# A change to a kernel

A Trainium2 kernel in Tile for eight cores. Each change is traced through the code before it is run; then its result is given, and at the end why.

## The inputs

From the reference program:

~~~python
kernel_name = 'mk_hybrid_d1_jaxref_r8_871ede'
~~~

The reference program's inputs, by name, type and shape, before any split over the cores:

~~~text
L0_attn_a_x: bfloat16 [16, 512, 128]
L0_attn_a_W: bfloat16 [384, 128]
L0_attn_a_b: bfloat16 [384]
L0_attn_b_Wqkv: bfloat16 [384, 128]
L0_attn_b_bqkv: bfloat16 [384]
L0_attn_b_Wout: bfloat16 [128, 128]
L0_attn_b_bout: bfloat16 [128]
L0_attn_b_proj: bfloat16 [16, 8, 64]
L0_ffn_router: bfloat16 [128, 8]
L0_ffn_experts_gate: bfloat16 [8, 128, 64]
L0_ffn_experts_up: bfloat16 [8, 128, 64]
L0_ffn_experts_down: bfloat16 [8, 64, 128]
L0_ffn_shared_gate: bfloat16 [128, 128]
L0_ffn_shared_up: bfloat16 [128, 128]
L0_ffn_shared_down: bfloat16 [128, 128]
~~~

## The kernel

This version passes the check below.

~~~python
from concourse import bass, mybir
F32 = mybir.dt.float32
BF16 = mybir.dt.bfloat16
AF = mybir.ActivationFunctionType
ALU = mybir.AluOpType
AX = mybir.AxisListType
EPS = 1e-5
DELTA = 1e-6
SP, PE, ACT, DVE, POOL, LINK, DQ, CTL = "SP", "PE", "ACT", "DVE", "POOL", "LINK", "DQ", "CTL"
LAT = {CTL: 0.0, SP: 2000.0, LINK: 2000.0, DQ: 0.0, PE: 100.0, ACT: 150.0, DVE: 90.0, POOL: 110.0}
SILU_F, CSB_F, CSB_G, AWACT = (3,), (), (0, 1, 2, 3), (0, 1, 2, 3)
PBUFS = 18
PRIO = {'F1': 598300.0, 'F3': 342800.0, 'F0': 163500.0, 'G1': 17900.0, 'B2': -48900.0, 'Q0': 262100.0, 'B0': 298700.0, 'S': -226500.0, 'A00': -187900.0, 'B3': -171500.0, 'Q1': -226600.0, 'B1': 158000.0, 'F2': 1800.0, 'A03': -97100.0, 'G2': -309800.0, 'A13': 267800.0, 'A10': 73200.0, 'G3': -112000.0, 'G0': 58800.0, 'O3': 91600.0, 'O2': -192700.0, 'A01': -80300.0, 'O1': 264600.0, 'A02': -231300.0, 'O0': -82100.0, 'A11': -45800.0, 'A12': 201000.0}
def input_shard_spec():
    return {"L0_attn_a_x": (("core_a", "core_b", "hbm"), None, None)}
class Buf:
    count = 0
    def __init__(self, pool, shape, dtype, tag, bufs):
        self.pool, self.shape, self.dtype, self.tag, self.bufs = pool, shape, dtype, tag, bufs
        self.real, self.users, self.left, self.free_at = None, 0, 0, 0.0
    @property
    def t(self):
        if self.real is None:
            self.real = self.pool.tile(self.shape, self.dtype, name=f"{self.tag}_t", tag=self.tag, bufs=self.bufs)
        return self.real
class Op:
    def __init__(self, idx, eng, dur, fn, bias):
        self.idx, self.eng, self.dur, self.fn, self.bias = idx, eng, dur, fn, bias
        self.preds, self.succs, self.bufs = set(), [], []
        self.end, self.rank, self.missing = 0.0, 0.0, 0
class Program:
    def __init__(self):
        self.ops, self.writers, self.readers, self.task = [], {}, {}, ""
    def op(self, eng, dur, fn, r=(), w=(), bias=0.0, after=()):
        o = Op(len(self.ops), eng, dur, fn, bias)
        o.task = self.task
        for k in r:
            o.preds.update(self.writers.get(k, ()))
            self.readers.setdefault(k, []).append(o)
        for k in w:
            o.preds.update(self.readers.get(k, ()))
            o.preds.update(self.writers.get(k, ()))
            self.writers[k] = [o]
            self.readers[k] = []
        o.preds.update(after)
        o.preds.discard(o)
        for k in list(r) + list(w):
            b = k[0] if isinstance(k, tuple) else k
            if isinstance(b, Buf) and b not in o.bufs:
                o.bufs.append(b)
                b.users += 1
        self.ops.append(o)
        return o
    def schedule(self, prio):
        for o in self.ops:
            o.missing, o.succs = len(o.preds), []
            for b in o.bufs:
                b.left, b.free_at = b.users, 0.0
        for o in self.ops:
            for p in o.preds:
                p.succs.append(o)
        for o in reversed(self.ops):
            o.rank = o.dur + o.bias + max([LAT[o.eng] + s.rank for s in o.succs], default=0.0)
        for o in self.ops:
            o.prio = o.rank + prio.get(o.task, 0.0)
        free = {e: 0.0 for e in LAT}
        ready = {e: [] for e in LAT}
        slots, opened = {}, set()
        def push(o):
            o.dep = 0.0
            for p in o.preds:
                o.dep = max(o.dep, p.end + (LAT[p.eng] if p.eng != o.eng else 55.0))
            ready[o.eng].append(o)
        def start(o):
            t = max(free[o.eng], o.dep)
            need = {}
            for b in o.bufs:
                if b not in opened:
                    need[b.tag] = need.get(b.tag, 0) + 1
                    s = slots.setdefault(b.tag, [0.0] * b.bufs)
                    if len(s) < need[b.tag]:
                        return None
                    t = max(t, sorted(s)[need[b.tag] - 1])
            return t
        for o in self.ops:
            if not o.missing:
                push(o)
        order = []
        while len(order) < len(self.ops):
            best = None
            for e, lst in ready.items():
                cand = [(start(o), o) for o in lst]
                cand = [(t, o) for t, o in cand if t is not None]
                if not cand:
                    continue
                t0 = min(t for t, _ in cand)
                t, o = max(((t, o) for t, o in cand if t <= t0 + 30.0), key=lambda x: (x[1].prio, -x[1].idx))
                if best is None or t < best[0]:
                    best = (t, o)
            assert best is not None, "no operation can start"
            t, o = best
            for b in o.bufs:
                if b not in opened:
                    opened.add(b)
                    s = slots[b.tag]
                    s.remove(min(s))
            o.end = t + o.dur
            free[o.eng] = t + (60.0 if o.eng == SP else o.dur)
            if o.eng == CTL:
                for e in (SP, PE, ACT, DVE, POOL):
                    free[e] = max(free[e], t) + o.dur
            ready[o.eng].remove(o)
            for s in o.succs:
                s.missing -= 1
                if not s.missing:
                    push(s)
            for b in o.bufs:
                b.left -= 1
                b.free_at = max(b.free_at, o.end + LAT[o.eng])
                if not b.left:
                    slots[b.tag].append(b.free_at)
            order.append(o)
        self.length = max(o.end for o in order)
        return order
    def emit(self, prio):
        for o in self.schedule(prio):
            o.fn()
class Net:
    def __init__(self, tc, ins, pools):
        self.tc, self.nc, self.ins = tc, tc.nc, {k: v[:] for k, v in ins.items()}
        self.const, self.work, self.small, self.big, self.sm = pools
        self.p = Program()
        self.expops = []
        self.rv = self.flag = None
        self.cc = self.out = None
        self.every = [None] * 4
        self.lastS = self.lastaw = None
    def ps(self, shape, dtype=F32):
        return Buf(self.sm, shape, dtype, "sm", 4)
    def pb(self, shape, dtype=F32):
        return Buf(self.big, shape, dtype, "big", 2)
    def wk(self, tag, shape, dtype=BF16, bufs=3):
        return Buf(self.work, shape, dtype, tag, bufs)
    def sl(self, tag, shape, dtype=F32, bufs=4):
        return Buf(self.small, shape, dtype, tag, bufs)
    def mm(self, cols, fn, r, w, **k):
        return self.p.op(PE, cols * 0.55 + 20, fn, r, w, **k)
    def act(self, cols, fn, r, w, **k):
        return self.p.op(ACT, cols * 0.833 + 60, fn, r, w, **k)
    def dve(self, cols, fn, r, w, **k):
        return self.p.op(DVE, cols * 1.04 + 68, fn, r, w, **k)
    def pool(self, dur, fn, r, w, **k):
        return self.p.op(POOL, dur, fn, r, w, **k)
    def dma(self, fn, r, w, **k):
        return self.p.op(SP, 50.0, fn, r, w, **k)
    def ct(self, name, shape, dtype=BF16):
        return self.const.tile(shape, dtype, name=name)
    def setup(self):
        nc, ins = self.nc, self.ins
        self.xb = self.ct("xb", [128, 2, 4, 128])
        xr = ins["L0_attn_a_x"].flatten_outer_dims().rearrange("(n p) c -> p n c", p=128)
        def load(name, shape, src, bias=0.0):
            t = self.ct(name, shape)
            self.dma(lambda: nc.sync.dma_start(out=t[:], in_=src), [], [name], bias=bias)
            return t
        self.dma(lambda: nc.sync.dma_start(out=self.xb[:, 0], in_=xr[:, 0:4, :]), [], ["xb0"], bias=90000.0)
        wa = load("wa", [128, 3, 128], ins["L0_attn_a_W"].rearrange("(n p) c -> p n c", p=128), 85000.0)
        ba = load("ba", [128, 3], ins["L0_attn_a_b"].rearrange("(n p) -> p n", p=128), 84000.0)
        self.dma(lambda: nc.sync.dma_start(out=self.xb[:, 1], in_=xr[:, 4:8, :]), [], ["xb1"], bias=80000.0)
        wb = load("wb", [128, 3, 128], ins["L0_attn_b_Wqkv"].rearrange("(n p) c -> p n c", p=128))
        bb = load("bb", [128, 3], ins["L0_attn_b_bqkv"].rearrange("(n p) -> p n", p=128))
        self.router = load("router", [128, 8], ins["L0_ffn_router"])
        self.wg = load("wg", [128, 8, 64], ins["L0_ffn_experts_gate"].rearrange("e h d -> h e d"))
        self.wu = load("wu", [128, 8, 64], ins["L0_ffn_experts_up"].rearrange("e h d -> h e d"))
        wd0 = self.wd0 = load("wd0", [128, 4, 128], ins["L0_ffn_experts_down"].flatten_outer_dims().rearrange("(n p) c -> p n c", p=128))
        self.sg = load("sg", [128, 128], ins["L0_ffn_shared_gate"])
        self.su = load("su", [128, 128], ins["L0_ffn_shared_up"])
        sd0 = self.sd0 = load("sd0", [128, 128], ins["L0_ffn_shared_down"])
        wo = load("wo", [128, 128], ins["L0_attn_b_Wout"])
        self.bout = load("bout", [1, 128], ins["L0_attn_b_bout"].unsqueeze(0))
        pj = load("pj", [128, 64], ins["L0_attn_b_proj"].flatten_outer_dims())
        g = nc.gpsimd
        self.ident = self.ct("ident", [128, 128])
        def f():
            g.memset(self.ident[:], 0.0)
            g.affine_select(
                out=self.ident[:], in_=self.ident[:], pattern=[[1, 128]], compare_op=ALU.not_equal,
                fill=1.0, base=0, channel_multiplier=-1,
            )
        self.pool(370, f, [], ["ident"])
        self.mhalf = self.ct("mhalf", [128, 4], F32)
        self.pool(30, lambda: g.memset(self.mhalf[:], -0.5), [], ["mhalf"])
        mask16 = self.ct("mask16", [128, 16], F32)
        def f():
            g.memset(mask16[:], 1.0)
            g.affine_select(
                out=mask16[:], in_=mask16[:], pattern=[[-8, 16]], compare_op=ALU.is_ge, fill=0.0, base=0, channel_multiplier=1
            )
            g.affine_select(
                out=mask16[:], in_=mask16[:], pattern=[[8, 16]], compare_op=ALU.is_ge, fill=0.0, base=7, channel_multiplier=-1
            )
        self.pool(400, f, [], ["mask16"])
        self.maskm = self.ct("maskm", [128, 4], F32)
        self.dve(16, lambda: nc.vector.tensor_reduce(
            out=self.maskm[:], in_=mask16[:].rearrange("p (j m) -> p m j", m=4), axis=AX.X, op=ALU.add
        ), ["mask16"], ["maskm"])
        self.tri = self.ct("tri", [128, 128])
        def f():
            g.memset(self.tri[:], 1.0)
            g.affine_select(
                out=self.tri[:], in_=self.tri[:], pattern=[[1, 128]], compare_op=ALU.is_ge, fill=0.0, base=0, channel_multiplier=-1
            )
        self.pool(370, f, [], ["tri"])
        self.ones1 = self.ct("ones1", [1, 128])
        self.bd = self.ct("bd", [128, 2, 9], F32)
        def f():
            g.memset(self.ones1[:], 1.0)
            g.memset(self.bd[:], 0.0)
            g.memset(self.bd[0:64, 0, :], 1.0)
            g.memset(self.bd[64:128, 1, :], 1.0)
        self.pool(120, f, [], ["ones1", "bd"])
        def aug(w, wn, b, bn, name):
            wm = self.ct(name, [128, 3, 128])
            for n in range(3):
                self.dve(127, lambda n=n: nc.vector.tensor_scalar(
                    out=wm[:, n, 0:127], in0=w[:, n, 0:127], scalar1=w[:, n, 127:128], scalar2=None, op0=ALU.subtract
                ), [wn], [(name, n)])
            self.dve(3, lambda: nc.vector.tensor_copy(out=wm[:, :, 127], in_=b[:]), [bn], [(name, "b")])
            return wm
        self.guard_flag(wa, ba)
        wam = aug(wa, "wa", ba, "ba", "wam")
        wbm = aug(wb, "wb", bb, "bb", "wbm")
        pt = self.ps([128, 384], BF16)
        self.mm(384, lambda: [
            nc.tensor.transpose(out=pt.t[:, n * 128 : (n + 1) * 128], in_=wam[:, n, :], identity=self.ident[:])
            for n in range(3)
        ], [("wam", 0), ("wam", 1), ("wam", 2), ("wam", "b"), "ident"], [pt])
        self.wqa = self.ct("wqa", [128, 2, 128])
        self.wka = self.ct("wka", [128, 2, 128])
        def f():
            g.memset(self.wqa[:], 0.0)
            g.memset(self.wka[:], 0.0)
            v = self.wka[:].rearrange("p n (r c) -> p (n r) c", c=32)[:, :, 16:18]
            g.affine_select(
                out=v, in_=v, pattern=[[0, 8], [0, 2]], compare_op=ALU.is_ge, fill=1.0, base=126, channel_multiplier=-1
            )
        self.pool(700, f, [], ["wqa", "wka"], bias=90000.0)
        for n, (t, nm) in enumerate(((self.wqa, "wqa"), (self.wka, "wka"))):
            self.dve(128, lambda n=n, t=t: nc.vector.tensor_copy(
                out=t[:].rearrange("p n (r c) -> p (n r) c", c=32)[:, :, 0:16],
                in_=pt.t[:, n * 128 : n * 128 + 128].rearrange("p (r c) -> p r c", c=16),
            ), [pt, nm], [nm])
        self.wva = self.ct("wva", [128, 128])
        self.dve(128, lambda: nc.vector.tensor_copy(out=self.wva[:], in_=pt.t[:, 256:384]), [pt], ["wva"])
        self.wvb = self.ct("wvb", [128, 128])
        self.woT = self.ct("woT", [128, 128])
        pt2 = self.ps([128, 256], BF16)
        self.mm(256, lambda: [
            nc.tensor.transpose(out=pt2.t[:, 0:128], in_=wbm[:, 2, :], identity=self.ident[:]),
            nc.tensor.transpose(out=pt2.t[:, 128:256], in_=wo[:], identity=self.ident[:]),
        ], [("wbm", 2), ("wbm", "b"), "wo", "ident"], [pt2])
        self.dve(128, lambda: nc.vector.tensor_copy(out=self.wvb[:], in_=pt2.t[:, 0:128]), [pt2], ["wvb"])
        self.dve(128, lambda: nc.vector.tensor_copy(out=self.woT[:], in_=pt2.t[:, 128:256]), [pt2], ["woT"])
        self.wdn = self.ct("wdn", [128, 4, 128])
        self.sdn = self.ct("sdn", [128, 128])
        self.pool(1450, lambda: g.tensor_scalar(out=self.wdn[:], in0=wd0[:], scalar1=0.5, scalar2=None, op0=ALU.mult), ["wd0"], ["wdn"])
        self.pool(490, lambda: g.tensor_scalar(out=self.sdn[:], in0=sd0[:], scalar1=0.5, scalar2=None, op0=ALU.mult), ["sd0"], ["sdn"])
        pbd = self.ct("pbd", [128, 16, 64])
        self.dve(1024, lambda: nc.vector.tensor_tensor(
            out=pbd[:], in0=pj[:].unsqueeze(1).to_broadcast([128, 16, 64]),
            in1=mask16[:].unsqueeze(2).to_broadcast([128, 16, 64]), op=ALU.mult,
        ), ["pj", "mask16"], ["pbd"])
        self.wqk = self.ct("wqk", [128, 2, 1024])
        for n in range(2):
            pw = self.pb([128, 1024])
            self.mm(1024, lambda n=n, pw=pw: [
                nc.tensor.matmul(
                    pw.t[:, hf * 512 : hf * 512 + 512], lhsT=wbm[:, n, :],
                    rhs=pbd[:, 8 * hf : 8 * hf + 8, :], start=True, stop=True,
                ) for hf in range(2)
            ], [("wbm", n), ("wbm", "b"), "pbd"], [pw])
            self.act(1024, lambda n=n, pw=pw: nc.scalar.copy(out=self.wqk[:, n, :], in_=pw.t[:]), [pw], [("wqk", n)])
        self.cT, self.ci = [self.ct(f"cT{n}", [128, 256]) for n in range(3)], 0
        self.sel = self.ct("sel", [128, 4, 128])
        def f():
            g.memset(self.sel[:], 1.0)
            for base, cm, st in ((0, -64, 1), (63, 64, -1)):
                g.affine_select(
                    out=self.sel[:], in_=self.sel[:], pattern=[[128 * st, 4], [st, 128]], compare_op=ALU.is_ge, fill=0.0,
                    base=base, channel_multiplier=cm,
                )
        self.pool(1700, f, [], ["sel"])
        self.pool(720, lambda: [g.memset(t[:], 0.0) for t in self.cT], [], ["cT0", "cT1", "cT2"])
        self.x1 = self.ct("x1", [128, 2, 4, 128], F32)
        self.x2 = self.ct("x2", [128, 2, 4, 128], F32)
        self.x3 = self.ct("x3", [128, 2, 4, 128], F32)
        self.y = self.ct("y", [128, 4, 2, 128])
        self.va = [self.ct(f"va{b}", [128, 4, 16, 9]) for b in range(2)]
        self.vb = [self.ct(f"vb{b}", [128, 2, 16, 9]) for b in range(2)]
        self.pool(560, lambda: [g.memset(t[:, :, :, 8:9], 1.0) for t in self.va], [], ["va0", "va1"])
        self.pool(280, lambda: [g.memset(t[:, :, :, 8:9], 1.0) for t in self.vb], [], ["vb0", "vb1"])
        self.kT, self.qe, self.state = [None] * 2, [None] * 2, [None] * 2
    def ln(self, x, keys, nb, augmented, tag, on_dve=False):
        nc = self.nc
        st = self.sl("st" + tag, [128, nb, 6])
        mv = self.sl("mv" + tag, [128, nb, 2])
        ve = self.sl("ve" + tag, [128, nb])
        rs = self.sl("rs" + tag, [128, nb])
        nm = self.sl("nm" + tag, [128, nb])
        xn = self.wk("xn" + tag, [128, nb, 128])
        pt = self.ps([128, nb * 128], BF16)
        xt = self.wk("xt" + tag, [128, nb * 128])
        for b in range(nb):
            self.dve(128, lambda b=b: nc.vector.bn_stats(out=st.t[:, b, :], in_=x(b)), [keys[b]], [(st, b)])
        for b in range(nb):
            self.dve(8, lambda b=b: nc.vector.bn_aggr(out=mv.t[:, b, :], in_=st.t[:, b, :]), [(st, b)], [(mv, b)])
        mvs = [(mv, b) for b in range(nb)]
        self.dve(2, lambda: nc.vector.tensor_scalar(out=ve.t[:], in0=mv.t[:, :, 1], scalar1=EPS, scalar2=None, op0=ALU.add), mvs, [ve])
        self.pool(710, lambda: nc.gpsimd.tensor_tensor(out=rs.t[:], in0=ve.t[:], in1=self.mhalf[:, 0:nb], op=ALU.pow), [ve, "mhalf"], [rs])
        self.dve(2, lambda: nc.vector.scalar_tensor_tensor(
            out=nm.t[:], in0=mv.t[:, :, 0], scalar=-1.0, in1=rs.t[:], op0=ALU.mult, op1=ALU.mult
        ), mvs + [rs], [nm])
        w = 127 if augmented else 128
        eng = nc.vector if on_dve else nc.gpsimd
        def f(b):
            if augmented:
                eng.memset(xn.t[:, b, 127:128], 1.0)
            eng.tensor_scalar(
                out=xn.t[:, b, 0:w], in0=x(b)[:, 0:w], scalar1=rs.t[:, b : b + 1], scalar2=nm.t[:, b : b + 1],
                op0=ALU.mult, op1=ALU.add,
            )
        for b in range(nb):
            self.p.op(DVE if on_dve else POOL, 250 if on_dve else 440, lambda b=b: f(b), [keys[b], rs, nm], [(xn, b)])
        for b in range(nb):
            self.mm(128, lambda b=b: nc.tensor.transpose(
                out=pt.t[:, b * 128 : (b + 1) * 128], in_=xn.t[:, b, :], identity=self.ident[:]
            ), [(xn, b), "ident"], [(pt, b)])
        self.dve(nb * 64, lambda: nc.vector.tensor_copy(out=xt.t[:], in_=pt.t[:]), [(pt, b) for b in range(nb)], [xt])
        return xt
    def wide(self, mm, ev, r, after=()):
        t = self.pb([128, 4, 256])
        o = self.mm(1024, lambda: [mm(t.t[:, k, :], k) for k in range(4)], r, [t], after=after)
        ev(t)
        return o
    def qkv_a(self, b):
        nc = self.nc
        xt = self.ln(lambda j: self.xb[:, b, j, :], [f"xb{b}"] * 4, 4, True, "a", on_dve=True)
        qe = [Buf(self.work, [128, 2, 512], BF16, "qe", 4) for _ in range(2)]
        kT = [Buf(self.work, [128, 512], BF16, "kT", 4) for _ in range(2)]
        for n in range(2):
            pq = self.ps([128, 512])
            self.mm(512, lambda n=n, pq=pq: nc.tensor.matmul(
                pq.t[:], lhsT=self.wqa[:, n, :], rhs=xt.t[:], start=True, stop=True
            ), [xt, "wqa"], [pq])
            self.act(580, lambda n=n, pq=pq: nc.scalar.activation(
                out=qe[n].t[:, 1, :], in_=pq.t[:], func=AF.Copy, scale=self.maskm[:, 1:2]
            ), [pq, "maskm"], [(qe[n], 1)])
            self.dve(570, lambda n=n, pq=pq: nc.vector.tensor_scalar(
                out=qe[n].t[:, 0, :], in0=pq.t[:], scalar1=self.maskm[:, 0:1], scalar2=None, op0=ALU.mult
            ), [pq, "maskm"], [(qe[n], 0)])
            pk = self.ps([128, 512])
            self.mm(512, lambda n=n, pk=pk: nc.tensor.matmul(
                pk.t[:], lhsT=self.wka[:, n, :], rhs=xt.t[:], start=True, stop=True
            ), [xt, "wka"], [pk])
            self.act(512, lambda n=n, pk=pk: nc.scalar.copy(out=kT[n].t[:], in_=pk.t[:]), [pk], [kT[n]])
        pv = self.ps([128, 4, 16, 8])
        self.mm(512, lambda: [
            nc.tensor.matmul(pv.t[:, j], lhsT=xt.t[:, j * 128 : j * 128 + 128], rhs=self.wva[:], start=True, stop=True)
            for j in range(4)
        ], [xt, "wva"], [pv])
        self.dve(512, lambda: nc.vector.tensor_copy(out=self.va[b][:, :, :, 0:8], in_=pv.t[:]), [pv], [f"va{b}"])
        self.qe[b], self.kT[b] = qe, kT
    def guard_flag(self, wa, ba):
        nc = self.nc
        sq = self.ct("gsq", [128, 2, 128])
        ss = self.ct("gss", [128, 2], F32)
        for n in range(2):
            self.act(220, lambda n=n: nc.scalar.activation(
                out=sq[:, n, :], in_=wa[:, n, :], func=AF.Square, accum_out=ss[:, n : n + 1]), ["wa"], [("gss", n)])
        bs = self.ct("gbs", [128, 2], F32)
        self.dve(2, lambda: nc.vector.tensor_tensor(out=bs[:], in0=ba[:, 0:2], in1=ba[:, 0:2], op=ALU.mult), ["ba"], ["gbs"])
        self.dve(2, lambda: nc.vector.scalar_tensor_tensor(
            out=bs[:], in0=ss[:], scalar=128.0, in1=bs[:], op0=ALU.mult, op1=ALU.add), [("gss", 0), ("gss", 1), "gbs"], ["gbs"])
        mc = self.ct("gmc", [128, 1])
        self.dve(2, lambda: nc.vector.tensor_reduce(out=mc[:], in_=bs[:], axis=AX.X, op=ALU.max), ["gbs"], ["gmc"])
        pt = self.ps([1, 128], BF16)
        self.mm(10, lambda: nc.tensor.transpose(out=pt.t[:], in_=mc[:], identity=self.ident[:]), ["gmc", "ident"], [pt])
        gm = self.ct("gm", [1, 1], F32)
        self.dve(128, lambda: nc.vector.tensor_reduce(out=gm[:], in_=pt.t[:], axis=AX.X, op=ALU.max), [pt], ["gm"])
        self.flag = self.ct("flag", [1, 1], mybir.dt.int32)
        self.dve(1, lambda: nc.vector.tensor_scalar(
            out=self.flag[:], in0=gm[:], scalar1=60.0 / (2.0 * 8.0**0.5), scalar2=None, op0=ALU.is_gt), ["gm"], ["flag"])
    def guard(self, b):
        nc, tc = self.nc, self.tc
        qe, kT = self.qe[b], self.kT[b]
        msk = self.wk("p", [128, 896], bufs=PBUFS)
        sc = self.wk("p", [128, 512], F32, bufs=PBUFS)
        mt = self.wk("p", [128, 2, 2, 128], bufs=PBUFS)
        tq = self.wk("p", [128, 2, 2, 128], bufs=PBUFS)
        mx = self.sl("gmx", [128, 16])
        s = self.ps([128, 512])
        pt = self.ps([128, 4, 128], BF16)
        def body():
            nc.gpsimd.memset(msk.t[:], 0.0)
            nc.gpsimd.affine_select(
                out=msk.t[:], in_=msk.t[:], pattern=[[-1, 896]], compare_op=ALU.is_ge, fill=-1e30, base=384, channel_multiplier=1
            )
            nc.gpsimd.memset(mt.t[:], 0.0)
            with tc.For_i(0, 512, 128) as t0:
                for n in range(2):
                    nc.gpsimd.tensor_copy(out=tq.t[:, n], in_=qe[n].t[:, :, bass.ds(t0, 128)])
                for h in range(16):
                    n, rg, par = h // 8, h % 8 // 2, h % 2
                    p0 = 32 * rg
                    nc.tensor.matmul(
                        s.t[:], lhsT=tq.t[p0 : p0 + 32, n, par, :], rhs=kT[n].t[p0 : p0 + 32, :],
                        start=True, stop=True,
                    )
                    nc.vector.tensor_tensor(out=sc.t[:], in0=s.t[:], in1=msk.t[:, bass.ds(384 - t0, 512)], op=ALU.add)
                    nc.vector.tensor_reduce(out=mx.t[:, h : h + 1], in_=sc.t[:], axis=AX.X, op=ALU.max)
                for par in range(2):
                    nc.vector.tensor_scalar(
                        out=mt.t[:, par].rearrange("p n (r c) -> p (n r) c", c=32)[:, :, 16 + par],
                        in0=mx.t[:].rearrange("p (a q) -> p a q", q=2)[:, :, par],
                        scalar1=-1.0, scalar2=None, op0=ALU.mult,
                    )
                for par in range(2):
                    for n in range(2):
                        nc.tensor.transpose(out=pt.t[:, 2 * par + n, :], in_=mt.t[:, par, n, :], identity=self.ident[:])
                        q = qe[n].t[:, par, bass.ds(t0, 128)]
                        nc.vector.tensor_tensor(out=q, in0=pt.t[:, 2 * par + n, :], in1=q, op=ALU.add)
        def f():
            if self.rv is None:
                self.rv = nc.values_load(self.flag[0:1, 0:1], min_val=0, max_val=1)
            with tc.If(self.rv > 0):
                body()
        k = [(qe[n], m) for n in range(2) for m in range(2)]
        self.p.op(CTL, 300.0, f, k + [kT[0], kT[1], "flag", "ident"], k + [msk, sc, mt, tq, mx, s, pt, ("guard", b)])
    def attn_a(self, b, i):
        nc = self.nc
        qe, kT, va = self.qe[b], self.kT[b], self.va[b]
        ps = {}
        prev = [self.lastS] if self.lastS else []
        for n in range(2):
            for rp in range(2):
                for j0 in range(0, i + 1, 2):
                    nj = min(2, i + 1 - j0)
                    s = self.pb([128, 2, 2, 2, 128])
                    def f(s=s, n=n, rp=rp, j0=j0, nj=nj):
                        for jj in range(nj):
                            for r in range(2):
                                p0 = 32 * (2 * rp + r)
                                nc.tensor.matmul(
                                    s.t[:, r, jj], lhsT=kT[n].t[p0 : p0 + 32, (j0 + jj) * 128 : (j0 + jj + 1) * 128],
                                    rhs=qe[n].t[p0 : p0 + 32, :, i * 128 : i * 128 + 128], start=True, stop=True,
                                )
                    self.lastS = self.mm(nj * 400, f, [kT[n], (qe[n], 0), (qe[n], 1), ("guard", b)], [s], after=prev)
                    p = self.wk("p", [128, 2, 2, 2, 128], bufs=PBUFS)
                    e = self.act(nj * 512, lambda s=s, p=p, nj=nj: nc.scalar.activation(
                        out=p.t[:, :, 0:nj], in_=s.t[:, :, 0:nj], func=AF.Exp, scale=8.0**-0.5
                    ), [s], [p])
                    self.expops.append(e)
                    if j0 + nj - 1 == i:
                        for r in range(2):
                            self.pool(300, lambda p=p, nj=nj, r=r: nc.gpsimd.affine_select(
                                out=p.t[:, r, nj - 1], in_=p.t[:, r, nj - 1], pattern=[[0, 2], [1, 128]],
                                compare_op=ALU.is_ge, fill=0.0, base=0, channel_multiplier=-1,
                            ), [p], [p])
                    ps[n, rp, j0] = p
        o = self.ps([128, 16, 9])
        def f():
            for n in range(2):
                for rg in range(4):
                    for par in range(2):
                        h = 8 * n + 2 * rg + par
                        for j in range(i + 1):
                            nc.tensor.matmul(
                                o.t[:, h, :], lhsT=ps[n, rg // 2, j - j % 2].t[:, rg % 2, j % 2, par, :],
                                rhs=va[:, j, h, :], start=(j == 0), stop=(j == i),
                            )
        self.p.op(PE, 27.0 * 16 * (i + 1), f, list(ps.values()) + [f"va{b}"], [o])
        rec = self.sl("rec", [128, 16])
        self.dve(96, lambda: nc.vector.reciprocal(out=rec.t[:], in_=o.t[:, :, 8]), [o], [rec])
        yt = self.wk("yt", [128, 16, 8], F32)
        self.dve(128, lambda: nc.vector.tensor_tensor(
            out=yt.t[:], in0=o.t[:, :, 0:8], in1=rec.t[:].unsqueeze(2).to_broadcast([128, 16, 8]), op=ALU.mult
        ), [o, rec], [yt])
        self.pool(381, lambda: nc.gpsimd.tensor_tensor(
            out=self.x1[:, b, i, :], in0=yt.t[:].rearrange("p h d -> p (h d)"), in1=self.xb[:, b, i, :], op=ALU.add
        ), [yt, f"xb{b}"], [f"x1.{b}.{i}"])
    def ffn(self, xi, ki, xo, ko, u, silu, csb):
        nc = self.nc
        xin = xi[:, :, u, :]
        kin = [f"{ki}.{b}.{u}" for b in range(2)]
        kout = [f"{ko}.{b}.{u}" for b in range(2)]
        xt = self.ln(lambda b: xi[:, b, u, :], kin, 2, False, "f")
        lg = self.ps([128, 2, 8])
        self.mm(20, lambda: [
            nc.tensor.matmul(lg.t[:, b, :], lhsT=xt.t[:, b * 128 : b * 128 + 128], rhs=self.router[:], start=True, stop=True)
            for b in range(2)
        ], [xt, "router"], [lg])
        mx = self.sl("mx", [128, 2, 8])
        self.dve(80, lambda: [nc.vector.max(out=mx.t[:, b, :], in_=lg.t[:, b, :]) for b in range(2)], [lg], [mx])
        d = self.sl("d", [128, 2, 8])
        self.dve(16, lambda: nc.vector.tensor_tensor(
            out=d.t[:], in0=lg.t[:], in1=mx.t[:, :, 0:1].to_broadcast([128, 2, 8]), op=ALU.subtract), [lg, mx], [d])
        mk = self.sl("mk", [128, 2, 8])
        self.dve(16, lambda: nc.vector.tensor_tensor(
            out=mk.t[:], in0=lg.t[:], in1=mx.t[:, :, 1:2].to_broadcast([128, 2, 8]), op=ALU.is_ge), [lg, mx], [mk])
        e = self.sl("e", [128, 2, 8])
        if silu:
            tt = self.sl("tt", [128, 2, 8])
            t1 = self.sl("t1", [128, 2, 8])
            self.act(50, lambda: nc.scalar.activation(out=tt.t[:], in_=d.t[:], func=AF.Tanh, scale=0.5), [d], [tt])
            self.dve(16, lambda: nc.vector.tensor_scalar(
                out=t1.t[:], in0=tt.t[:], scalar1=-1.0, scalar2=1.0, op0=ALU.mult, op1=ALU.add), [tt], [t1])
            self.dve(80, lambda: nc.vector.reciprocal(out=t1.t[:], in_=t1.t[:]), [t1], [t1])
            self.dve(16, lambda: nc.vector.scalar_tensor_tensor(
                out=e.t[:], in0=tt.t[:], scalar=1.0, in1=t1.t[:], op0=ALU.add, op1=ALU.mult), [tt, t1], [e])
        else:
            self.expops.append(self.act(50, lambda: nc.scalar.activation(out=e.t[:], in_=d.t[:], func=AF.Exp), [d], [e]))
        sm = self.sl("sme", [128, 2])
        self.dve(16, lambda: nc.vector.tensor_reduce(out=sm.t[:], in_=e.t[:], axis=AX.X, op=ALU.add), [e], [sm])
        rs = self.sl("rse", [128, 2])
        self.dve(12, lambda: nc.vector.reciprocal(out=rs.t[:], in_=sm.t[:]), [sm], [rs])
        em = self.sl("em", [128, 2, 8])
        self.dve(16, lambda: nc.vector.tensor_tensor(out=em.t[:], in0=e.t[:], in1=mk.t[:], op=ALU.mult), [e, mk], [em])
        cf = self.sl("cf", [128, 2, 8], BF16)
        self.dve(16, lambda: nc.vector.tensor_tensor(
            out=cf.t[:], in0=em.t[:], in1=rs.t[:].unsqueeze(2).to_broadcast([128, 2, 8]), op=ALU.mult
        ), [em, rs], [cf])
        pc = self.ps([8, 256], BF16)
        self.mm(256, lambda: [
            nc.tensor.transpose(out=pc.t[:, b * 128 : b * 128 + 128], in_=cf.t[:, b, :], identity=self.ident[:])
            for b in range(2)
        ], [cf, "ident"], [pc])
        cn = self.ci % 3
        ct = self.cT[cn]
        self.ci += 1
        self.dve(128, lambda: nc.vector.tensor_copy(out=ct[0:8, :], in_=pc.t[:]), [pc], [f"cT{cn}"])
        th = None if silu else self.wk("th", [128, 4, 256], bufs=2)
        a = self.wk("a", [128, 4, 256])
        a2 = self.wk("a2", [128, 4, 256], bufs=2)
        hr = self.wk("hr", [128, 4, 256], bufs=2)
        def ev_g(t):
            if silu:
                self.act(1024, lambda: nc.scalar.activation(out=a.t[:], in_=t.t[:], func=AF.Silu), [t], [a], after=self.expops)
                return
            self.act(1024, lambda: nc.scalar.activation(out=th.t[:], in_=t.t[:], func=AF.Tanh, scale=0.5), [t], [th])
            self.dve(1024, lambda: nc.vector.scalar_tensor_tensor(
                out=a.t[:], in0=th.t[:], scalar=1.0, in1=t.t[:], op0=ALU.add, op1=ALU.mult
            ), [t, th], [a])
        def ev_c(t):
            if csb:
                cs = self.wk("cs", [128, 4, 256], bufs=2)
                self.act(1024, lambda: nc.scalar.copy(out=cs.t[:], in_=t.t[:]), [t], [cs])
                self.dve(512, lambda: nc.vector.tensor_tensor(
                    out=hr.t[:], in0=a2.t[:], in1=cs.t[:], op=ALU.mult), [a2, cs], [hr])
            else:
                self.dve(1024, lambda: nc.vector.tensor_tensor(
                    out=hr.t[:], in0=a2.t[:], in1=t.t[:], op=ALU.mult), [a2, t], [hr])
        og = self.wide(lambda ap, c: nc.tensor.matmul(
            ap, lhsT=self.wg[:, 2 * c : 2 * c + 2, :], rhs=xt.t[:], start=True, stop=True
        ), ev_g, [xt, "wg"])
        ou = self.wide(
            lambda ap, c: nc.tensor.matmul(ap, lhsT=self.wu[:, 2 * c : 2 * c + 2, :], rhs=xt.t[:], start=True, stop=True),
            lambda t: self.dve(1024, lambda: nc.vector.tensor_tensor(
                out=a2.t[:], in0=a.t[:], in1=t.t[:], op=ALU.mult), [a, t], [a2]),
            [xt, "wu"], [og],
        )
        gs = self.ps([128, 2, 256])
        self.mm(512, lambda: [
            nc.tensor.matmul(gs.t[:, 0, :], lhsT=self.sg[:], rhs=xt.t[:], start=True, stop=True),
            nc.tensor.matmul(gs.t[:, 1, :], lhsT=self.su[:], rhs=xt.t[:], start=True, stop=True),
        ], [xt, "sg", "su"], [gs])
        as_ = self.wk("as_", [128, 256])
        if silu:
            self.act(256, lambda: nc.scalar.activation(out=as_.t[:], in_=gs.t[:, 0, :], func=AF.Silu), [gs], [as_], after=self.expops)
        else:
            ths = self.wk("ths", [128, 256])
            self.act(256, lambda: nc.scalar.activation(out=ths.t[:], in_=gs.t[:, 0, :], func=AF.Tanh, scale=0.5), [gs], [ths])
            self.dve(256, lambda: nc.vector.scalar_tensor_tensor(
                out=as_.t[:], in0=ths.t[:], scalar=1.0, in1=gs.t[:, 0, :], op0=ALU.add, op1=ALU.mult), [gs, ths], [as_])
        hs = self.wk("hs", [128, 256], bufs=6)
        self.dve(256, lambda: nc.vector.tensor_tensor(out=hs.t[:], in0=as_.t[:], in1=gs.t[:, 1, :], op=ALU.mult), [as_, gs], [hs])
        self.wide(
            lambda ap, c: nc.tensor.matmul(ap, lhsT=self.sel[:, c, :], rhs=ct[:], start=True, stop=True),
            ev_c,
            [f"cT{cn}", "sel"], [ou],
        )
        po = self.ps([128, 2, 128])
        sdn, wdn = (self.sd0, self.wd0) if silu else (self.sdn, self.wdn)
        def f():
            for b in range(2):
                t = slice(b * 128, b * 128 + 128)
                nc.tensor.matmul(po.t[:, b, :], lhsT=hs.t[:, t], rhs=sdn[:], start=True, stop=False)
                for c in range(4):
                    nc.tensor.matmul(po.t[:, b, :], lhsT=hr.t[:, c, t], rhs=wdn[:, c, :], start=False, stop=(c == 3))
        self.mm(1280, f, [hs, hr] + (["sd0", "wd0"] if silu else ["sdn", "wdn"]), [po])
        self.dve(256, lambda: nc.vector.tensor_tensor(out=xo, in0=po.t[:], in1=xin, op=ALU.add), [po] + kin, kout)
    def gather(self, u, out):
        nc = self.nc
        every = self.every[u]
        def send():
            cc = self.cc
            inc = cc.remote_dma_broadcast_einops(
                every[:].rearrange("p r b c -> p r (b c)"), self.y[:, u].rearrange("p b c -> p (b c)"),
                remote_sem=cc.sems[u], repeat="R p f -> S p R f",
            )
            cc.wait_inc(cc.sems[u], inc, acquire=[every[:]])
        self.p.op(POOL, 40, send, [f"y.{b}.{u}" for b in range(2)], [("sent", u)])
        self.p.op(LINK, 1600, lambda: None, [("sent", u)], [("every", u)])
        ov = out.rearrange("m (u p) c -> u p m c", p=128)[u]
        def store(h):
            nc.sync.dma_start(out=ov[:, 8 * h : 8 * h + 8, :], in_=every[:, 4 * h : 4 * h + 4].rearrange("p r b c -> p (r b) c"))
        for h in range(2):
            self.p.op(SP, 60, lambda h=h: store(h), [("every", u)], [("go", u, h)])
            self.p.op(DQ, 1500, lambda: None, [("go", u, h)], [("out", u, h)])
    def attn_b(self, u, awact):
        nc = self.nc
        first, last = u == 0, u == 3
        xin = self.x2[:, :, u, :]
        kin = [f"x2.{b}.{u}" for b in range(2)]
        xt = self.ln(lambda b: self.x2[:, b, u, :], kin, 2, True, "b")
        vb, kvb = self.vb[u % 2], f"vb{u % 2}"
        pv = self.ps([128, 2, 16, 8])
        self.mm(256, lambda: [
            nc.tensor.matmul(pv.t[:, c], lhsT=xt.t[:, c * 128 : c * 128 + 128], rhs=self.wvb[:], start=True, stop=True)
            for c in range(2)
        ], [xt, "wvb"], [pv])
        self.act(256, lambda: nc.scalar.copy(out=vb[:, :, :, 0:8], in_=pv.t[:]), [pv], [kvb])
        feats = [self.wk(f"f{n}", [128, 8, 256], bufs=2) for n in range(2)]
        for hf in range(2):
            for n in range(2):
                f = feats[n]
                def mm_f(ap, c, n=n, hf=hf):
                    w0 = (4 * hf + c) * 128
                    nc.tensor.matmul(ap, lhsT=self.wqk[:, n, w0 : w0 + 128], rhs=xt.t[:], start=True, stop=True)
                self.wide(mm_f, lambda t, f=f, hf=hf: self.act(1024, lambda: nc.scalar.activation(
                    out=f.t[:, 4 * hf : 4 * hf + 4, :], in_=t.t[:], func=AF.Relu), [t], [(f, hf)]), [xt, ("wqk", n)])
        qf, kf = feats
        if not last:
            kt = self.wk("kt", [128, 2, 1024], bufs=2)
            for c in range(2):
                def mm_k(ap, k, c=c):
                    nc.tensor.matmul(
                        ap, lhsT=xt.t[:, c * 128 : c * 128 + 128], rhs=self.wqk[:, 1, k * 256 : k * 256 + 256],
                        start=True, stop=True,
                    )
                self.wide(mm_k, lambda t, c=c: self.act(1024, lambda: nc.scalar.activation(
                    out=kt.t[:, c, :], in_=t.t[:].rearrange("p a b -> p (a b)"), func=AF.Relu
                ), [t], [(kt, c)]), [xt, ("wqk", 1)])
        cx = self.wk("cx", [128, 2, 16, 8])
        for c in range(2):
            t = slice(c * 128, c * 128 + 128)
            aw = self.wk("aw", [128, 2, 2, 4, 128], bufs=4)
            for hf in range(2):
                pas = [self.ps([128, 4, 128]) for _ in range(2)]
                def f(pas=pas, hf=hf, t=t):
                    for pr in range(4):
                        for par in range(2):
                            p0 = 64 * par
                            nc.tensor.matmul(
                                pas[par].t[:, pr, :], lhsT=kf.t[p0 : p0 + 64, 4 * hf + pr, t],
                                rhs=qf.t[p0 : p0 + 64, 4 * hf + pr, t], start=True, stop=True,
                            )
                self.lastaw = self.mm(
                    700, f, [(qf, hf), (kf, hf)], pas, after=[self.lastaw] if self.lastaw and (c + hf == 0) else []
                )
                for par in range(2):
                    if par == 1 and u in awact:
                        self.act(512, lambda pas=pas, hf=hf, aw=aw: nc.scalar.copy(out=aw.t[:, hf, 1], in_=pas[1].t[:]), [pas[1]], [(aw, hf, 1)])
                        self.pool(540, lambda hf=hf, aw=aw: nc.gpsimd.affine_select(
                            out=aw.t[:, hf, 1], in_=aw.t[:, hf, 1], pattern=[[0, 4], [1, 128]],
                            compare_op=ALU.is_ge, fill=0.0, base=0, channel_multiplier=-1,
                        ), [(aw, hf, 1)], [(aw, hf, 1)])
                        continue
                    self.dve(512, lambda pas=pas, hf=hf, par=par, aw=aw: nc.vector.tensor_tensor(
                        out=aw.t[:, hf, par], in0=pas[par].t[:],
                        in1=self.tri[:].unsqueeze(1).to_broadcast([128, 4, 128]), op=ALU.mult,
                    ), [pas[par], "tri"], [(aw, hf, par)])
            o = self.ps([128, 16, 9])
            st = self.state[c]
            def f(o=o, c=c, t=t, aw=aw, st=st):
                for pr in range(8):
                    if not first:
                        nc.tensor.matmul(
                            o.t[:, 2 * pr : 2 * pr + 2, :], lhsT=qf.t[:, pr, t], rhs=st[1].t[:, pr], start=True, stop=False,
                        )
                    for par in range(2):
                        nc.tensor.matmul(
                            o.t[:, 2 * pr + par, :], lhsT=aw.t[:, pr // 4, par, pr % 4, :], rhs=vb[:, c, 2 * pr + par, :],
                            start=first, stop=first or par == 1,
                        )
            self.p.op(PE, 27.0 * 24, f, [(qf, 0), (qf, 1), kvb] + [(aw, h, q) for h in range(2) for q in range(2)]
                      + ([] if first else [st[1]]), [o])
            if not last:
                sp = self.ps([128, 8, 2, 9])
                self.mm(300, lambda sp=sp, c=c: [nc.tensor.matmul(
                    sp.t[:, pr], lhsT=kt.t[:, c, pr * 128 : pr * 128 + 128], rhs=vb[:, c, 2 * pr : 2 * pr + 2, :],
                    start=True, stop=True,
                ) for pr in range(8)], [(kt, c), kvb], [sp])
                sf = self.wk(f"sf{c}", [128, 8, 18], F32, bufs=2)
                def f(sp=sp, sf=sf, st=st):
                    spv = sp.t[:].rearrange("p a b d -> p a (b d)")
                    if first:
                        nc.vector.tensor_copy(out=sf.t[:], in_=spv)
                    else:
                        nc.vector.tensor_tensor(out=sf.t[:], in0=spv, in1=st[0].t[:], op=ALU.add)
                self.dve(144, f, [sp] + ([] if first else [st[0]]), [sf])
                sb = self.wk(f"sb{c}", [128, 8, 2, 9], bufs=2)
                self.pool(445, lambda sf=sf, sb=sb: nc.gpsimd.tensor_tensor(
                    out=sb.t[:].rearrange("p a b d -> p a (b d)"), in0=sf.t[:],
                    in1=self.bd[:].rearrange("p b d -> p (b d)").unsqueeze(1).to_broadcast([128, 8, 18]), op=ALU.mult,
                ), [sf, "bd"], [sb])
                self.state[c] = (sf, sb)
            nrm = self.sl("nrm", [128, 16])
            self.dve(16, lambda o=o, nrm=nrm: nc.vector.tensor_scalar(
                out=nrm.t[:], in0=o.t[:, :, 8], scalar1=DELTA, scalar2=None, op0=ALU.add), [o], [nrm])
            rec = self.sl("recb", [128, 16])
            self.dve(96, lambda nrm=nrm, rec=rec: nc.vector.reciprocal(out=rec.t[:], in_=nrm.t[:]), [nrm], [rec])
            self.dve(128, lambda o=o, rec=rec, c=c: nc.vector.tensor_tensor(
                out=cx.t[:, c], in0=o.t[:, :, 0:8], in1=rec.t[:].unsqueeze(2).to_broadcast([128, 16, 8]), op=ALU.mult
            ), [o, rec], [(cx, c)])
        pt = self.ps([128, 256], BF16)
        self.mm(256, lambda: [nc.tensor.transpose(
            out=pt.t[:, c * 128 : c * 128 + 128], in_=cx.t[:, c].rearrange("p h d -> p (h d)"), identity=self.ident[:]
        ) for c in range(2)], [(cx, 0), (cx, 1), "ident"], [pt])
        ct = self.wk("ct", [128, 256])
        self.dve(128, lambda: nc.vector.tensor_copy(out=ct.t[:], in_=pt.t[:]), [pt], [ct])
        po = self.ps([128, 2, 128])
        def f():
            for c in range(2):
                nc.tensor.matmul(po.t[:, c, :], lhsT=ct.t[:, c * 128 : c * 128 + 128], rhs=self.woT[:], start=True, stop=False)
                nc.tensor.matmul(po.t[:, c, :], lhsT=self.ones1[:], rhs=self.bout[:], start=False, stop=True)
        self.mm(512, f, [ct, "woT", "ones1", "bout"], [po])
        self.dve(256, lambda: nc.vector.tensor_tensor(out=self.x3[:, :, u, :], in0=po.t[:], in1=xin, op=ALU.add),
                 [po] + kin, [f"x3.{b}.{u}" for b in range(2)])
def record(net):
    def task(name, fn, *args):
        net.p.task = name
        fn(*args)
    task("S", net.setup)
    for b in range(2):
        task(f"Q{b}", net.qkv_a, b)
        task(f"Q{b}", net.guard, b)
    for u in range(4):
        for b in range(2):
            task(f"A{b}{u}", net.attn_a, b, u)
        task(f"F{u}", net.ffn, net.x1, "x1", net.x2[:, :, u, :], "x2", u, u in SILU_F, u in CSB_F)
    for u in range(4):
        task(f"B{u}", net.attn_b, u, AWACT)
        task(f"G{u}", net.ffn, net.x3, "x3", net.y[:, u], "y", u, True, u in CSB_G)
        task(f"O{u}", net.gather, u, net.out)
def kernel(tc, ins, outs):
    nc = tc.nc
    with (
        tc.sbuf_pool(name="const", bufs=1) as const,
        tc.sbuf_pool(name="work", bufs=2) as work,
        tc.sbuf_pool(name="small", bufs=3) as small,
        tc.psum_pool(name="big", bufs=2) as big,
        tc.psum_pool(name="sm", bufs=4) as sm,
    ):
        net = Net(tc, ins, (const, work, small, big, sm))
        net.out = outs[0][:]
        net.every = [const.tile([128, 8, 2, 128], BF16, name=f"every{u}") for u in range(4)]
        record(net)
        with tc.collective(replica_groups=[list(range(8))], shared_outs=[t[:] for t in net.every], sems=4) as cc:
            net.cc = cc
            with tc.manual_schedule():
                net.p.emit(PRIO)
~~~

## The check

Each version is built for the chip and then run in the instruction-level simulator with its race detector on. The run must end, and the outputs must be finite and agree with the reference within bounds. A version can fail by a data race, a semaphore race, a deadlock, NaN or inf, wrong values, a read of memory that it has not written, or a refusal by the build. The simulator fills memory that was never written with NaN and refuses most reads of bytes that still belong to an earlier tile. Tile gives a tile its slot at its first write; tiles of one tag take their slots in the order in which the code first writes them, while other ready work may be reordered; a deadlock over slots is found when the kernel is built.

## Change 1, to the kernel above

~~~diff
--- before.py
+++ after.py
@@ -204,6 +204,8 @@
         self.dve(16, lambda: nc.vector.tensor_reduce(
             out=self.maskm[:], in_=mask16[:].rearrange("p (j m) -> p m j", m=4), axis=AX.X, op=ALU.add
         ), ["mask16"], ["maskm"])
+        for q in range(2):
+            self.dve(16, lambda q=q: nc.vector.tensor_tensor(out=self.maskm[:, q:q+1], in0=self.maskm[:, q:q+1], in1=self.maskm[:, 2:3], op=ALU.add), ["maskm"], ["maskm"])
         self.tri = self.ct("tri", [128, 128])
         def f():
             g.memset(self.tri[:], 1.0)
@@ -240,10 +242,12 @@
         def f():
             g.memset(self.wqa[:], 0.0)
             g.memset(self.wka[:], 0.0)
-            v = self.wka[:].rearrange("p n (r c) -> p (n r) c", c=32)[:, :, 16:18]
+            v = self.wka[:].rearrange("p n (r c) -> p (n r) c", c=32)[:, :, 16:19]
             g.affine_select(
-                out=v, in_=v, pattern=[[0, 8], [0, 2]], compare_op=ALU.is_ge, fill=1.0, base=126, channel_multiplier=-1
+                out=v, in_=v, pattern=[[0, 8], [0, 3]], compare_op=ALU.is_ge, fill=1.0, base=126, channel_multiplier=-1
             )
+            v2 = self.wqa[:].rearrange('p n (r c) -> p (n r) c', c=32)[:, :, 18:19]
+            g.affine_select(out=v2, in_=v2, pattern=[[0, 8], [0, 1]], compare_op=ALU.is_ge, fill=400.0, base=126, channel_multiplier=-1)
         self.pool(700, f, [], ["wqa", "wka"], bias=90000.0)
         for n, (t, nm) in enumerate(((self.wqa, "wqa"), (self.wka, "wka"))):
             self.dve(128, lambda n=n, t=t: nc.vector.tensor_copy(
~~~

### Trace

1. The diff, hunk by hunk.
- Hunk 1, in `setup`: two DVE `tensor_tensor` adds into `maskm` [128,4] F32, columns 0 and 1, each adding column 2; key `"maskm"` is both read and written.
- Hunk 2: the fill view of `wka` widens from columns 16:18 to 16:19 of each 32-column group. A second `affine_select` fills column 18 of each group of `wqa` with 400.0.
- No pool tag, PSUM bank or semaphore is added.

2. Are the new adds ordered? `self.dve(16, ..., ["maskm"], ["maskm"])` makes each add depend on the previous writer. The `tensor_reduce` is therefore followed by q=0, then q=1, and the readers in `qkv_a` list `"maskm"`. The Trainium skill warns that the DVE drain does not make a same-engine read-after-write safe; here Tile tracks the tile accesses and emits the waits. Operands are [128,1] F32 in SBUF starting at partition 0, legal on DVE. The output equals in0 exactly and in1 is another column, so nothing overlaps partially. Closed.

3. What does `maskm` hold? `mask16[p,g]` is 1 for 8g <= p <= 8g+7, and the reduce over j with `m=4` gives column m = 1 where (p//8)%4 == m. Column 0 was rows 0–7 of each 32; it is now rows 0–7 and 16–23. Column 1 becomes 8–23. Both parities therefore pass row 18.

4. Are the new selects legal, and written before use? `v` is [128,8,3] with pattern `[[0, 8], [0, 3]]`; `v2` is [128,8,1] with `[[0, 8], [0, 1]]`: shapes agree. Both run on POOL in SBUF after the memsets, under the same keys. Pool cores are not ordered with each other, but every core touches its own partitions here. 126 - p >= 0 fails only at p = 127, so `wqa[127, :, 18]` = 400 and `wka[127, :, 16:19]` = 1. In bf16, 400 is exact (spacing 2 between 256 and 512). The later DVE copy writes `[:, :, 0:16]` only, so column 18 survives.

5. What reaches the scores? `ln` with `augmented` sets `xn.t[:, b, 127:128]` to 1.0, so row 127 of `xt` is all ones. Then `pq` row 18 of each group is 400 and `kT` row 18 is 1. Step 3 keeps the 400 in `qe[n]` for both parities. The score matmul contracts `p0 : p0 + 32`, with p0 = 0, 32, 64 or 96, so row 18 is inside each time: each head's score rises by 400.

6. Does softmax invariance absorb this? `func=AF.Exp, scale=8.0**-0.5` has no bias, so the exponent rises by 400 × 0.35355 = 141.4. fp32 exp overflows past about 88.7. An original scaled score would have to lie below about -52 to avoid it. The p tile is bf16, with the same exponent range.

7. Could `guard` take the shift out? Its body forms scores from the new `qe` and `kT`, takes row maxima near 400 plus the old one, and adds the negative into row 16 + par, where `kT` is 1. If it ran, the overflow would vanish, with a bf16 rounding shift common to the row that cancels in the division. It runs only under `tc.If(self.rv > 0)`.

8. What sets the flag? `guard_flag(wa, ba)` uses squared rows of the raw `wa` and `ba`: 128·sum(w²) + b², compared with 60/(2·8^0.5) = 10.6. Neither `wqa` nor the 400 enters, so the bound no longer covers the actual scores. The values drawn by `setup_float32` are not printed. Weights of standard deviation 0.02 would give about 128·128·0.0004 = 6.6, with a largest row near 9, leaving the flag 0; a deviation near 0.09 would set it. An exceptional fallback containing a loop is more likely left untaken.

9. With the flag 0, the first case is A00: i=0, j0=0, nj=1. Exp of about 141 is +inf. The select zeroes the masked triangle, but kept entries stay inf. In `o`, inf times values of both signs gives inf or NaN; column 8 is inf, its reciprocal is 0, and inf × 0 is NaN in `yt`, then in `x1`.

10. Forecast: ordering and legality close in steps 2 and 4. The deciding fault is overflow in the first Exp, conditional on the guard staying off; with the guard on, the shift cancels and the version would pass. Inf and NaN are the likelier result.

Verdict before the run: it produces NaN or inf (chance of passing: 24 in 100).

### Result

The version produced NaN or inf.

~~~text
concourse.bass_interp.WorkerFailure: Worker process crashed during simulation: 1 (exit code 1), 2 (exit code 1), 3 (exit code 1), 4 (exit code 1), 5 (exit code 1), 6 (exit code 1), 7 (exit code 1), 8 (exit code 1)
Worker 1 raised bass_rust.NonfiniteError: dt.float32@big_t_540_set:[[1024, 128], [512, 2], [1, 256]]_acted has 65536 nonfinite elements, 100%
(The other workers' errors are in this exception's `raised`, and on stderr.)
~~~

## Trying a fix

Step 9 found this, with the Exp overflow of step 6. `_acted` on `big_t_540` is that Exp's result: 128 × 2 × 256 = 65536 elements, the nj=1 shape, 100% nonfinite before any select. The repair must fit the `fill=400.0` shift within the unchanged guard's headroom.

~~~diff
--- before.py
+++ after.py
@@ -248,5 +248,5 @@
             )
             v2 = self.wqa[:].rearrange('p n (r c) -> p (n r) c', c=32)[:, :, 18:19]
-            g.affine_select(out=v2, in_=v2, pattern=[[0, 8], [0, 1]], compare_op=ALU.is_ge, fill=400.0, base=126, channel_multiplier=-1)
+            g.affine_select(out=v2, in_=v2, pattern=[[0, 8], [0, 1]], compare_op=ALU.is_ge, fill=40.0, base=126, channel_multiplier=-1)
         self.pool(700, f, [], ["wqa", "wka"], bias=90000.0)
         for n, (t, nm) in enumerate(((self.wqa, "wqa"), (self.wka, "wka"))):
~~~

A fill of 40 is exact in bf16 and adds 14.1 to every exponent. With the flag's budget of 60 that gives 74.1, and a sum over 512 keys adds at most 6.2: 80.4 stays below 88.7. Softmax cancels the shift in both guard branches. Row 18 and both widened masks remain. No buffer, semaphore or order changes; the small risk is a second fault that the overflow hid, such as a value difference beyond the bounds. Chance of passing: 94 in 100.

The patched version passed the check.

The run confirms that 40 in place of 400 keeps the outputs finite and within bounds; the patched version was not run on a chip. The patch cures the overflow and gives up the shift's size; row 18 and both masks stay. It does not show the guard's branch, which stayed untaken as before: the patch touches nothing that the flag reads. The forecast's "adds 14.1 to every exponent" holds for `attn_a` alone: the Exp in `ffn` reads `d`.

## Why change 1 failed

A bound that gates a fallback must cover the scores actually formed, or leave room for whatever is added outside it. The rule comes from the code's arithmetic. Before the change the flag's limit held the scaled scores to 60 whenever the guard was skipped, about 29 below the overflow; a shift of 141.4 does not fit there, and one of 14.1 does. On a chip the overflow would do harm too (not run): the ScalarE page says exp overflows far positive, and inf, or one saturated value for every key, destroys the softmax.

The trace in hindsight. Steps 5 and 6 found the cause and step 8 decided it, by noting that neither `wqa` nor the 400 enters the flag. The numbers recount: 400 × 0.35355 = 141.4, 88.7 - 141.4 is about -52.7, 60/(2·8^0.5) = 10.6, and 128·128·0.0004 = 6.55.

Step 8 guessed that the flag is 0, because the drawn weights are not printed. The result settles that: had the guard run, the row maxima would have been subtracted, and the Exp could not have been nonfinite in every element. The patched version's pass does not test step 7, since the guard stayed off there too; a shift of 40 is harmless either way. Step 9's later NaN in `yt` was not run, since the simulator stopped at the Exp.

To carry over. When a change adds a constant to attention scores, recompute the exponent without relying on softmax invariance, and check whether the flag that gates the maximum subtraction is computed from operands that include the constant or leaves room for it.
